# A change to a kernel

A Trainium2 kernel in raw Bass. Each change is traced through the code before it is run; then its result is given, and at the end why.

## The kernel

This version passes the check below. Parts that the changes do not touch are left out, as marked.

~~~python
from contextlib import ExitStack
import numpy as np
import concourse.bass as bass
from concourse import mybir
F32 = mybir.dt.float32
BF16 = mybir.dt.bfloat16
U32 = mybir.dt.uint32
ALU = mybir.AluOpType
ACT = mybir.ActivationFunctionType
AX = mybir.AxisListType.X
P = 128
NB = 32
# ... lines 13 to 23 left out
NH, DH = 4, 32
CH = 32
NP = NH * GB
# ... lines 27 to 31 left out
a_y/0 s_a a_ga/0 a_s0/0 a_km/0 s_m a_y/1 a_kt/0 a_err/0 a_s0/1 a_ga/1 a_km/1 a_dots/0 a_y/2 a_kt/1 s_x a_err/1 a_c/0
a_s0/2 c_v/0 a_dots/1 a_y/3 c_v/1 c_v/2 a_s1/0 a_out/0 a_ga/2 a_c/1 c_v/3 a_ga/3 a_km/2 a_y/6 a_s0/3 a_s1/1 a_y/7
a_out/1 a_km/3 a_kt/2 a_ga/6 a_kt/3 a_na/0 a_err/2 x_tr/0 a_na/1 a_dots/2 a_s0/6 a_km/6 x_v/0 a_ga/7 a_err/3 x_q/0
x_tr/1 a_s0/7 a_load/0 x_sc/0 a_kt/6 a_c/2 s_f a_dots/3 x_q/1 x_v/1 a_s1/2 x_ex/0 a_out/2 x_sc/1 a_km/7 a_c/3 x_pT/0
x_ex/1 x_pv/0 a_na/2 a_err/6 s_b1 x_pT/1 x_na/0 a_s1/3 s_w x_pv/1 x_hF/0 x_tr/2 s_b2 c_q/0 a_dots/6 a_kt/7 x_q/2 x_na/1
c_sc/0 c_ex/0 x_sc/2 a_err/7 a_out/3 x_hF/1 c_pT/0 x_ex/2 c_pv/0 c_q/1 a_c/6 a_na/3 c_sc/1 c_na/0 x_v/2 a_dots/7 s_y
s_g1 c_hF/0 x_pT/2 x_tr/3 c_w1/0 c_ex/1 a_s1/6 x_pv/2 x_q/3 x_na/2 c_ft/0 a_c/7 x_v/3 s_g2 a_out/6 x_sc/3 c_fa/0 x_hF/2
c_pT/1 a_s1/7 x_ex/3 s_g3 c_q/2 c_pv/1 a_na/6 a_out/7 c_sc/2 c_nb/0 x_pT/3 c_v/6 f_tr/0 c_na/1 s_g4 x_pv/3 f_lg/0 c_ex/2
x_tr/6 c_hF/1 f_lt/0 f_mu/0 x_na/3 f_hid.0-4/0 f_cnt/0 a_na/7 x_hF/3 x_q/6 f_hid.5/0 f_gl/0 x_tr/7 c_w1/1 c_q/3 x_sc/6
c_pT/2 c_sc/3 x_ex/6 c_ft/1 c_pv/2 f_gw/0 x_q/7 f_e.0-1/0 c_ex/3 f_e.2/0 x_sc/7 f_d.0/0 c_fa/1 f_d.1/0 x_pT/6 x_v/6
c_na/2 f_d.2/0 f_e.3/0 c_pT/3 x_ex/7 f_e.4-5/0 x_pv/6 c_pv/3 c_nb/1 f_d.3-5/0 f_tr/1 c_hF/2 f_lg/1 x_na/6 f_out/0 f_lt/1
x_v/7 c_w1/2 f_mu/1 x_pT/7 f_na/0 f_hid.0-1/1 b_tr/0 c_na/3 x_hF/6 x_pv/7 f_cnt/1 b_q/0 f_hid.2/1 f_gl/1 c_ft/2 c_hF/3
c_q/6 f_hid.3/1 b_k/0 x_na/7 b_v/0 f_gw/1 b_ks/0 c_sc/6 x_hF/7 f_hid.4/1 f_e.0/1 b_qs/0 b_vs/0 f_e.1/1 c_fa/2 c_q/7
f_hid.5/1 c_ex/6 f_d.0/1 f_e.2-3/1 f_d.1/1 c_sc/7 c_w1/3 f_e.4/1 c_nb/2 f_e.5/1 f_d.2/1 b_sh/0 c_pT/6 a_load/1 f_d.3/1
c_ft/3 b_ez/0 f_d.4-5/1 c_ex/7 f_tr/2 f_out/1 c_pv/6 b_q2/0 f_lg/2 b_k2/0 f_lt/2 c_pT/7 c_fa/3 b_ss/0 f_mu/2 c_na/6
c_v/7 f_na/1 f_hid.0/2 c_hF/6 f_hid.1/2 b_qn/0 c_pv/7 c_nb/3 c_w1/6 f_hid.2/2 b_tr/1 f_cnt/2 f_tr/3 b_vT/0 b_gg/0 c_ft/6
f_lg/3 f_gl/2 b_k/1 b_q/1 c_na/7 c_fa/6 b_fir/0 b_kk/0 f_lt/3 b_v/1 f_hid.3/2 f_hid.0/3 f_mu/3 c_hF/7 f_hid.4/2 f_gw/2
b_ag/0 f_hid.1/3 c_w1/7 b_sol/0 a_load/2 b_x.0/0 f_e.0/2 b_x.1/0 f_e.1-2/2 b_ks/1 b_x.2/0 f_cnt/3 b_x.3/0 f_e.3/2 b_qs/1
b_x.4/0 c_nb/6 b_q2/1 f_e.4/2 b_x.5/0 f_hid.5/2 f_d.0-1/2 b_k2/1 b_ss/1 b_x.6/0 f_e.5/2 f_d.2-3/2 b_x.7/0 f_d.4/2 f_gl/3
b_vs/1 b_x.8/0 f_d.5/2 f_out/2 b_x.9/0 f_hid.2/3 b_x.10/0 c_ft/7 f_gw/3 b_vT/1 b_x.11/0 c_park/6 f_e.0/3 b_sh/1 b_x.12/0
f_e.1/3 b_x.13-14/0 b_qn/1 b_x.15/0 f_e.2/3 b_x.16/0 f_na/2 b_gg/1 b_x.17-18/0 f_hid.3/3 b_tr/2 b_x.19/0 b_v/2 b_x.20/0
f_hid.4/3 b_x.21/0 b_ez/1 b_vs/2 b_x.22-23/0 b_q/2 b_x.24/0 b_k/2 b_x.25/0 c_fa/7 a_load/3 b_x.26-27/0 b_fir/1 f_d.0/3
f_e.3/3 b_x.28/0 b_kk/1 b_x.29/0 f_e.4/3 b_sh/2 b_x.30/0 f_hid.5/3 b_x.31/0 f_d.1/3 f_e.5/3 b_x.32/0 b_qs/2 f_d.2/3
b_x.33-34/0 b_ez/2 b_ks/2 b_x.35-37/0 f_d.3/3 b_ag/1 b_sol/1 f_d.4/3 b_x.38/0 b_k2/2 b_x.39/0 f_d.5/3 f_out/3
b_x.40-43/0 c_nb/7 b_x.44/0 b_vT/2 b_x.45-51/0 b_x.0/1 b_x.52/0 b_x.1/1 b_q2/2 b_x.53/0 c_park/7 b_ss/2 b_x.2/1 f_na/3
b_x.54-56/0 b_tr/3 b_x.57-60/0 b_x.3/1 b_x.61/0 b_x.4-6/1 b_xo/0 b_qn/2 b_x.7/1 b_gg/2 b_rs/0 b_v/3 b_x.8-12/1 b_q/3
b_xt/0 b_vs/3 b_x.13/1 b_rl/0 b_x.14-16/1 b_k/3 b_qs/3 b_x.17-18/1 b_fir/2 b_u.0/0 b_x.19-20/1 b_kk/2 b_p.0/0 b_ks/3
b_x.21-22/1 b_u.1/0 b_x.23-31/1 b_p.1/0 b_x.32-33/1 b_k2/3 b_q2/3 b_sh/3 b_x.34-41/1 b_ez/3 b_x.42-44/1 b_ss/3
b_x.45-49/1 b_ag/2 b_u.2/0 b_sol/2 b_x.50-51/1 b_qn/3 b_x.52-53/1 b_gg/3 b_x.54-55/1 b_vT/3 b_x.0/2 b_fir/3 b_x.1/2
# ... lines 61 to 69 left out
b_x.55-57/3 b_u.1/2 b_x.58/3 b_lt/0 b_x.59/3 b_o/1 b_x.60/3 b_p.1/2 b_x.61/3 b_xo/3 b_oT/1 b_w/0 b_rs/3 b_mx.0/0 b_oF/1
b_xt/3 b_mx.1/0 b_u.2/2 b_mx.2-3/0 b_rl/3 b_ac/0 b_p.2/2 b_ms/0 b_at/2 b_r.0/1 b_u.3/2 b_u.0/3 b_on/0 b_us/2 y_v/0 y_k/0
b_p.0/3 b_nF/0 b_o/2 b_u.1/3 b_wo/0 a_load/4 b_oT/2 b_p.1/3 b_na/0 b_r.1/1 b_u.2/3 b_oF/2 a_y/4 y_tr/0 b_p.2/3 b_lg/1
b_u.3/3 b_at/3 y_q/0 b_lt/1 a_s0/4 b_w/1 b_mx.0/1 y_sc/0 b_mx.1-2/1 b_us/3 b_mx.3/1 y_ex/0 b_r.0/2 b_ac/1 b_r.1/2 b_o/3
b_lg/2 b_ms/1 a_ga/4 a_km/4 y_pT/0 a_kt/4 b_oT/3 y_k/1 b_on/1 a_err/4 b_lt/2 y_pv/0 b_nF/1 b_oF/3 b_w/2 b_mx.0-1/2
b_wo/1 a_dots/4 b_r.0/3 y_na/0 b_na/1 b_mx.2/2 a_load/5 b_mx.3/2 a_y/5 b_ac/2 b_ms/2 a_c/4 b_r.1/3 y_tr/1 g_tr/0 b_lg/3
a_ga/5 y_q/1 g_b0/0 b_on/2 a_s1/4 g_h.0/0 a_km/5 y_sc/1 b_nF/2 g_lg/0 a_out/4 b_wo/2 a_s0/5 g_d.0/0 a_kt/5 f_load/6
y_ex/1 g_h.1/0 y_v/1 g_h.2/0 a_na/4 a_err/5 y_pT/1 g_h.3/0 b_na/2 y_pv/1 x_tr/4 b_lt/3 a_dots/5 c_v/4 y_k/2 g_d.1/0
b_w/3 y_na/1 x_v/4 g_wd/0 g_h.4/0 y_tr/2 f_tr/6 y_v/2 b_mx.0/3 a_c/5 g_d.2/0 x_q/4 g_b1/0 g_tr/1 b_mx.1/3 y_q/2 x_sc/4
b_mx.2/3 g_h.5/0 a_s1/5 y_sc/2 g_h.0/1 g_d.3/0 b_mx.3/3 y_ex/2 g_b0/1 x_ex/4 a_out/5 g_d.0/1 f_hid.0/6 g_h.1/1 y_pT/2
g_h.2/1 x_pT/4 g_h.3/1 a_na/5 g_b1/1 f_hid.1/6 c_v/5 g_b2/0 g_d.1/1 g_h.6/0 b_ac/3 x_pv/4 g_d.4/0 g_h.4/1 x_na/4 g_d.5/0
g_h.7/0 y_pv/2 x_tr/5 g_b3.0/0 g_h.8/0 x_q/5 b_ms/3 x_hF/4 x_v/5 g_b2/1 y_na/2 g_e1/0 c_q/4 x_sc/5 g_d.2/1 g_b3.0/1
x_ex/5 g_d.6/0 g_e0/0 c_sc/4 g_b3.1/0 g_lg/1 c_ex/4 g_d.7-8/0 g_b4/0 x_pT/5 g_tr/2 b_on/3 g_wd/1 y_k/3 g_h.9/0 c_pT/4
# ... lines 83 to 86 left out
g_b6/1 g_b7/0 g_b3.1/2 g_d.3/2 g_e2/0 f_mu/4 g_wd/2 y_na/3 g_d.6/1 f_hid.0/4 c_fa/5 g_h.9/1 g_b4/2 g_h.4/2 g_tr/3
g_h.5/2 g_e0/2 f_hid.1-2/4 c_nb/5 g_d.7/1 f_cnt/4 f_hid.3/4 g_b0/3 g_b5/2 f_tr/5 f_gl/4 f_hid.2/7 f_hid.4/6 g_lg/3
g_d.8/1 f_hid.4/4 f_lg/5 f_gw/4 g_st/0 g_b7/1 f_lt/5 f_hid.3/7 f_hid.0/5 f_e.0/4 f_hid.1/5 f_e.1/4 f_mu/5 f_hid.2/5
f_hid.4/7 g_b1/3 g_e2/1 f_hid.5/6 g_d.4/2 g_b6/2 g_h.6/2 f_e.2/4 g_b2/3 g_d.9/1 g_h.7/2 g_na/0 f_d.0/4 f_cnt/5 f_d.1/4
f_gl/5 f_e.3/4 g_wd/3 g_d.5/2 f_hid.5/4 g_h.0/3 f_e.4-5/4 f_d.2/4 f_gw/5 g_h.8/2 g_b7/2 f_e.0/5 f_lg/6 g_e3/1 g_e1/2
f_hid.3/5 f_d.3/4 g_st/1 f_d.4/4 f_lt/6 f_d.5/4 f_e.1/5 g_d.6/2 f_out/4 f_e.2/5 g_h.9/2 f_mu/6 g_d.7/2 g_b3.0/3
g_h.1-2/3 f_na/4 f_hid.4/5 g_d.8/2 f_e.3-4/5 b_tr/4 f_d.0/5 g_d.9/2 g_out/0 g_b3.1/3 f_cnt/6 g_e3/2 f_hid.5/5 f_gl/6
b_v/4 f_e.5/5 b_k/4 b_vs/4 f_d.1-2/5 g_na/1 g_b4/3 b_q/4 f_d.3/5 g_d.0/3 f_d.4/5 g_h.3/3 f_gw/6 f_d.5/5 g_b5/3 b_qs/4
g_e2/2 g_d.1/3 g_st/2 b_ks/4 f_e.0-1/6 b_k2/4 g_d.2/3 b_sh/4 f_lg/7 f_out/5 g_h.4/3 f_e.2/6 g_b6/3 f_e.3/6 g_h.5/3
f_d.0/6 g_d.3/3 f_na/5 f_e.4/6 f_lt/7 f_e.5/6 g_d.4-5/3 b_tr/5 f_mu/7 f_d.1-2/6 b_q2/4 g_out/1 g_h.6/3 b_v/5 f_d.3/6
b_vT/4 g_e0/3 f_d.4/6 b_ss/4 b_vs/5 f_d.5/6 b_sh/5 f_out/6 b_ez/4 g_h.7/3 g_d.6/3 g_e1/3 b_qn/4 g_na/2 g_h.8/3 f_cnt/7
b_k/5 g_out/2 b_gg/4 g_h.9/3 f_na/6 f_gl/7 b_ks/5 b_q/5 b_fir/4 g_b7/3 f_gw/7 g_e2/3 b_kk/4 f_e.0-1/7 b_qs/5 g_d.7/3
b_q2/5 b_k2/5 f_e.2-3/7 g_d.8/3 b_ag/4 g_d.9/3 b_tr/6 g_e3/3 b_vT/5 f_e.4/7 g_st/3 b_q/6 b_v/6 b_ss/5 b_sol/4 b_ez/5
b_k/6 b_x.0-1/4 b_vs/6 b_x.2-5/4 b_qn/5 b_ks/6 g_na/3 b_x.6-9/4 b_gg/5 b_x.10-14/4 b_qs/6 b_x.15-17/4 b_fir/5
b_x.18-19/4 b_kk/5 f_d.0/7 b_x.20/4 f_d.1-2/7 b_sh/6 b_x.21-28/4 b_q2/6 b_x.29/4 f_d.3/7 b_ag/5 b_k2/6 b_x.30/4
f_hid.5/7 b_x.31/4 b_ss/6 f_e.5/7 b_x.32-33/4 f_d.4/7 b_x.34/4 b_ez/6 b_x.35/4 b_sol/5 b_x.36-37/4 f_d.5/7 b_x.38/4
f_out/7 b_x.39-42/4 b_x.0/5 b_x.43-44/4 b_x.1/5 b_x.45-46/4 b_x.2/5 b_x.47/4 g_out/3 b_x.3/5 b_x.48/4 b_x.4/5 b_x.49/4
b_qn/6 b_x.50/4 b_vT/6 b_x.5/5 b_x.51/4 b_x.6/5 b_x.52/4 b_x.7/5 b_x.53/4 b_x.8/5 b_x.54/4 f_na/7 b_x.9/5 b_x.55/4
# ... lines 105 to 109 left out
b_x.9/6 b_ez/7 b_x.54/5 b_k2/7 b_x.10/6 b_x.55/5 b_x.11/6 b_x.56/5 b_x.12/6 b_x.57/5 b_x.13/6 b_x.58/5 b_x.14/6 b_x.59/5
b_x.15/6 b_x.60/5 b_ss/7 b_x.16/6 b_x.61/5 b_x.17-18/6 b_qn/7 b_x.19-20/6 b_u.2/4 b_x.21/6 b_xo/5 b_x.22-23/6 b_rs/5
# ... lines 112 to 117 left out
b_x.42-45/7 b_u.1/6 b_x.46/7 b_lt/4 b_x.47-53/7 b_w/4 b_x.54/7 b_r.0/5 b_p.1/6 b_x.55/7 b_mx.0/4 b_x.56/7 b_u.2/6
b_x.57/7 b_mx.1/4 b_x.58/7 b_mx.2/4 b_x.59/7 b_mx.3/4 b_x.60/7 b_p.2/6 b_x.61/7 b_ac/4 b_r.1/5 b_xo/7 b_u.3/6 b_ms/4
b_us/6 b_at/6 b_on/4 b_lg/5 b_rs/7 y_k/4 y_v/4 b_o/6 b_lt/5 b_xt/7 b_nF/4 b_oT/6 b_w/5 b_mx.0/5 b_rl/7 b_wo/4 b_oF/6
b_mx.1/5 b_u.0/7 b_r.0/6 b_na/4 b_p.0/7 b_mx.2-3/5 b_ac/5 b_u.1/7 b_r.1/6 b_ms/5 b_p.1/7 b_u.2/7 b_lg/6 y_tr/4 b_p.2/7
b_lt/6 b_u.3/7 b_at/7 b_us/7 y_q/4 y_k/5 y_sc/4 y_v/5 b_on/5 b_w/6 y_ex/4 b_o/7 b_mx.0/6 b_nF/5 y_pT/4 b_oT/7 b_mx.1/6
b_wo/5 y_pv/4 b_oF/7 b_mx.2-3/6 b_na/5 y_na/4 b_ac/6 b_r.0/7 b_ms/6 b_r.1/7 y_tr/5 g_tr/4 b_on/6 b_lg/7 y_q/5 g_b0/4
b_nF/6 b_lt/7 g_h.0/4 y_sc/5 g_h.1/4 b_w/7 y_ex/5 g_b1/4 b_wo/6 g_d.0/4 g_h.2/4 b_mx.0/7 y_pT/5 g_d.1/4 g_b2/4 b_na/6
g_h.3/4 b_mx.1/7 g_d.2/4 g_h.4/4 y_tr/6 y_pv/5 y_k/6 b_mx.2-3/7 y_q/6 g_d.3-4/4 g_h.5/4 y_na/5 g_b3.0/4 g_h.6/4 g_lg/4
b_ac/7 y_sc/6 b_ms/7 g_tr/5 g_b3.1/4 y_v/6 y_ex/6 g_wd/4 b_on/7 g_b0/5 g_b4/4 g_h.0/5 b_nF/7 y_pT/6 g_h.1/5 g_d.5/4
g_e0/4 b_wo/7 g_b1/5 g_b5/4 g_d.0/5 y_pv/6 y_k/7 g_d.1/5 g_b2/5 g_d.6/4 b_na/7 g_h.2/5 y_na/6 y_tr/7 g_h.3/5 g_tr/6
g_e1/4 y_q/7 g_h.0/6 g_d.2/5 g_lg/5 y_v/7 y_sc/7 g_wd/5 y_ex/7 g_b0/6 g_h.1/6 y_pT/7 g_h.2/6 g_h.7/4 g_h.4/5 y_pv/7
g_b1/6 g_b3.0/5 g_b6/4 g_b3.1/5 g_d.3/5 g_h.5/5 g_d.0/6 y_na/7 g_h.8/4 g_h.3/6 g_tr/7 g_b4/5 g_d.7/4 g_h.0-1/7 g_e0/5
g_b0/7 g_h.2/7 g_d.0/7 g_b2/6 g_h.3/7 g_b5/5 g_b7/4 g_d.1/7 g_b6/5 g_b3.0/6 g_h.6/5 g_h.4/7 g_d.2/7 g_d.1/6 g_b3.1/6
g_b1/7 g_h.5/7 g_h.9/4 g_h.4/6 g_d.4/5 g_h.7/5 g_b2/7 g_d.3/7 g_lg/6 g_d.2/6 g_e2/4 g_h.6/7 g_d.8/4 g_d.5/5 g_wd/6
g_h.5/6 g_b4/6 g_b3.0/7 g_b5/6 g_d.3/6 g_h.8/5 g_d.6/5 g_d.9/4 g_b7/5 g_b3.1/7 g_d.7/5 g_lg/7 g_e1/5 g_b6/6 g_h.9/5
g_h.6/6 g_wd/7 g_e3/4 g_e2/5 g_d.4/6 g_b7/6 g_d.8/5 g_e2/6 g_e0/6 g_h.7/6 g_d.5/6 g_st/4 g_d.9/5 g_b4/7 g_e1/6 g_d.6/6
# ... lines 134 to 172 left out
for _name, _n in (("a_y", 1), ("a_s0", 1), ("a_km", 1), ("a_kt", 1), ("a_ga", 1), ("a_err", 1), ("a_dots", 1), ("a_s1", 1), ("x_tr", 1),
                  ("x_q", 1), ("x_v", 1), ("c_v", 1), ("x_pT", 1), ("x_hF", 1), ("c_q", 1),
                  ("c_pT", 1), ("c_hF", 1), ("c_w1", 1), ("f_tr", 1), ("f_lg", 1), ("f_lt", 1), ("f_gw", 1), ("f_e", 6),
                  ("b_tr", 1), ("b_q", 1), ("b_k", 1), ("b_v", 1), ("b_ss", 1), ("b_vT", 1), ("b_qn", 1),
                  ("b_u", 4), ("b_p", 3), ("b_o", 1), ("b_oT", 1),
                  ("b_oF", 1), ("b_r", 2), ("b_lg", 1), ("b_lt", 1), ("b_mx", 4), ("b_nF", 1), ("b_wo", 1),
# ... lines 179 to 201 left out
    def wait_ge(self, sem, value):
        if value > self.seen.get(sem, 0):
            self.e.wait_ge(sem, value)
            self.seen[sem] = value
    def link(self):
        self.n += 1
        return self.done, 1
    def settle(self):
        self.wait_ge(self.done, self.n)
# ... lines 211 to 227 left out
def hd(ap):
    return ap.rearrange("p (q d) -> p q d", d=DH)
def rep(ap, n):
    return ap.unsqueeze(2).to_broadcast([ap.shape[0], ap.shape[1], n])
def rep_b(ap):
    return ap.unsqueeze(1).to_broadcast([P, GB, ap.shape[1]])
def flat(ap):
    return ap.rearrange("p a b c -> p (a b c)") if len(ap.shape) == 4 else ap.rearrange("p a b -> p (a b)")
# ... lines 236 to 240 left out
def program(nc, ctx, dram, cols, out):
# ... lines 242 to 244 left out
    def sem(name):
        if name not in sems:
            sems[name] = ctx.enter_context(nc.semaphore(name))
        return sems[name]
# ... lines 249 to 252 left out
    def slot(g, i, n=1):
        first = (g % NA * NSLOT + (i + NSLOT // 2 * (g // NA)) % NSLOT) * GT
        return pool[:, first:first + n * GT]
# ... lines 256 to 258 left out
    def rank(steps, below=99):
        at = {}
        for entry in order:
            if entry[0] in steps and entry[1] < below:
# ... lines 263 to 268 left out
    for p_ in ("l0a", "const", "rows", "once_l0", "l0x", "l0f", "l1a", "once_rows", "once_l1", "l1x", "l1f"):
        n_ = sum(width for _, width in cols[p_].values())
# ... lines 271 to 298 left out
    small = {}
    for i_ in range(NA):
# ... lines 301 to 303 left out
        for g_, own, first in ((i_, 0, 40), (i_ + NA, 800, 844)):
# ... lines 305 to 315 left out
            v_.update(carve(tile, 40, ss=(GB, NH), rr=(GB, NH), z=(GB, 8), gg=(NH, GB),
                            padj=(GB, NH), cm=(GB, NH), rq=(GB, NH), wt=(GB, 20), mq=(NP,), ms=(NP,), inverse=(GB, NH)))
# ... lines 318 to 340 left out
    def sync(e):
# ... lines 342 to 419 left out
        def b_ms(g, k):
# ... lines 421 to 428 left out
        steps = dict(c_park=c_park, f_load=f_load, b_sh=b_sh, b_ag=b_ag, b_sol=b_sol, b_xo=b_xo, b_xt=b_xt, b_rs=b_rs, b_rl=b_rl, b_ms=b_ms, g_out=g_out)
# ... lines 430 to 459 left out
        for name, k, g in order:
            if name == "a_load" and g >= NA and g not in EARLY:
                a_load(g, k)
            if name in steps:
                steps[name](g, k)
        for a in range(NA):
            o.wait_ge(sem(f"out{a}"), 16 * (NG // NA))
    def tensor(e):
# ... lines 468 to 551 left out
        def a_y(g, k):
            landed(o, "l0a")
            o.wait_ge(*loaded("xF_in", g))
            f = begin("a_y", g)
# ... lines 556 to 560 left out
        def a_s0(g, k):
            got("a_y", g)
# ... lines 563 to 590 left out
        def a_dots(g, k):
            o.wait_ge(sem("squares"), nth[g])
            f = begin("a_dots", g)
            e.matmul(f.ap[:, 0:3 * GB], ones, flat(small[g]["vec"]), start=True, stop=True).then_inc(f.filled, 1)
# ... lines 595 to 763 left out
        def b_qn(g, k):
            got("b_ss", g)
            f = begin("b_qn", g)
# ... lines 767 to 782 left out
        def by_head(step, g, i):
            heads_f = [begin(step, g, f"h{h}") for h in range(NH)]
            for b in range(GB):
                for h in range(NH):
                    r_ = slice(DH * h, DH * h + DH)
# ... lines 788 to 794 left out
        def b_p(g, k):
# ... lines 796 to 799 left out
            for b in range(GB):
                for h in range(NH):
                    q = h * GB + b
                    m = e.matmul(f.ap[CH * h:CH * h + CH, DH * b:DH * b + DH], kkt[0:CH * c, q, CH * c:CH * c + CH],
                                 hd(slot(g, 14))[0:CH * c, q, :], start=True, stop=True)
            m.then_inc(f.filled, 1)
        def b_u(g, k):
# ... lines 807 to 812 left out
            for b in range(GB):
                for h in range(NH):
                    h_, n = slice(CH * h, CH * h + CH), b * 4 + c
                    m = e.matmul(f.ap[h_, DH * b:DH * b + DH], hd(slot(g, 13))[h_, n, :], hd(slot(g, 12))[h_, c * GB + b, :],
# ... lines 817 to 821 left out
        def b_o(g, k):
# ... lines 823 to 826 left out
            for b in range(GB):
                for h in range(NH):
                    q = h * GB + b
                    m = e.matmul(f.ap[DH * h:DH * h + DH, part(b)], hd(slot(g, 14))[:, q, :], att[:, q, :], start=True, stop=True)
# ... lines 831 to 853 left out
        def b_lt(g, k):
            got("b_lg", g)
            f = begin("b_lt", g)
            e.transpose(f.ap[:, 0:P], slot(g, 15)[:, 0:P], ident).then_inc(f.filled, 1)
        def b_mx(g, k):
            got("b_fir", g, f"h{k}")
            turn(begin("b_mx", g, "s", k), slot(g, 3 + k))
# ... lines 861 to 963 left out
        steps = dict(s_a=s_a, s_x=s_x, s_b1=s_b1, s_w=s_w, s_y=s_y, s_g1=s_g1, s_g2=s_g2, s_g3=s_g3,
                     a_y=a_y, a_s0=a_s0, a_km=a_km, a_kt=a_kt, a_ga=a_ga, a_err=a_err, a_dots=a_dots, a_c=a_c, a_s1=a_s1, a_out=a_out,
# ... lines 966 to 968 left out
                     b_tr=b_tr, b_q=b_q, b_k=b_k, b_v=b_v, b_ss=b_ss, b_vT=b_vT, b_qn=b_qn, b_fir=b_fir, b_kk=b_kk,
                     b_p=b_p, b_u=b_u, b_at=b_at, b_o=b_o, b_oT=b_oT, b_oF=b_oF, b_r=b_r, b_lg=b_lg, b_lt=b_lt, b_mx=b_mx,
# ... lines 971 to 973 left out
        for name, k, g in order:
            if name in steps:
                steps[name](g, k)
    def vector(e):
        o = Own(e, sem("vector_done"))
# ... lines 979 to 999 left out
        def s_a(g, k):
# ... lines 1001 to 1012 left out
            e.tensor_tensor(t_["m0col2"], rate_rows[:, :, :], rep(hb[:, 0:2], GB), ALU.mult).then_inc(*o.link())
            o.settle()
            e.tensor_reduce(rate_bias[:, :], flat(t_["m0col2"]), AX, ALU.add).then_inc(made, 1)
# ... lines 1016 to 1027 left out
        def s_b1(g, k):
# ... lines 1029 to 1031 left out
            e.tensor_copy(flat(taps[:, 1:3, :]), f.ap[:, 0:8]).then_inc(f.emptied, 1)
            e.tensor_copy(taps[:, 0, :], wt("l1a", "q_taps")).then_inc(made, 1)
        def s_w(g, k):
# ... lines 1035 to 1038 left out
            e.tensor_copy(flat(taps_by_row[:, :, :]), f.ap[:, 0:4 * nfg]).then_inc(f.emptied, 1)
# ... lines 1040 to 1155 left out
        def a_c(g, k):
# ... lines 1157 to 1161 left out
            got(fill("a_y", g))
            e.tensor_tensor(y, y, rep(c1, HALF), ALU.mult).then_inc(*o.link())
            o.wait_ge(f.filled, f.n)
            o.settle()
            e.tensor_tensor(t, u, rep(c2, HALF), ALU.mult).then_inc(f.emptied, 1)
# ... lines 1167 to 1219 left out
        def f_lt(g, k):
# ... lines 1221 to 1235 left out
            e.scalar_tensor_tensor(out=flat(lim), in0=flat(lim), scalar=0.2, in1=flat(gap), op0=ALU.mult,
                                   op1=ALU.is_ge).then_inc(*o.link())
            e.tensor_scalar(flat(gap), flat(gap), 0.0, None, ALU.max).then_inc(sem("gap_made"), 1)
# ... lines 1239 to 1245 left out
        def f_mu(g, k):
# ... lines 1247 to 1253 left out
            e.tensor_tensor(flat(gap), flat(gap), flat(lim), ALU.mult).then_inc(*o.link())
# ... lines 1255 to 1257 left out
            e.tensor_reduce(flat(mult), gap.rearrange("p a b c -> p (a b) c"), AX, ALU.add).then_inc(*o.link())
# ... lines 1259 to 1265 left out
            e.tensor_tensor(cs[:, :, 0:3], cs[:, :, 0:3], rep(tot, 3), ALU.is_lt).then_inc(*o.link())
# ... lines 1267 to 1280 left out
            e.tensor_tensor(rw, rw, rep(tot, 8), ALU.mult).then_inc(*o.link())
        def f_cnt(g, k):
# ... lines 1283 to 1296 left out
            e.tensor_tensor(gl, gl, rep(mxe, 9), ALU.subtract).then_inc(sem("logits_made"), 1)
        def f_gl(g, k):
# ... lines 1299 to 1305 left out
            e.tensor_tensor(gl, gl, rep(mxe, 9), ALU.mult).then_inc(*o.link())
# ... lines 1307 to 1309 left out
            e.tensor_tensor(rw, rw, rep(mxe, 8), ALU.mult).then_inc(*o.link())
# ... lines 1311 to 1337 left out
        def b_qn(g, k):
            v, f = small[g], full("b_qn", g)
# ... lines 1340 to 1344 left out
        def b_gg(g, k):
            v = small[g]
            ss, z, gg, padj, cm = (v[n] for n in ("ss", "z", "gg", "padj", "cm"))
# ... lines 1348 to 1353 left out
            e.tensor_scalar(padj, z[:, :, 4:8], 0.09, 0.9, ALU.mult, ALU.add).then_inc(*o.link())
            o.settle()
            e.tensor_tensor(padj, padj, z[:, :, 4:8], ALU.mult).then_inc(*o.link())
            o.settle()
            e.tensor_scalar(cm, padj, -1.0, 1.0, ALU.mult, ALU.add).then_inc(*o.link())
        def b_kk(g, k):
            o.settle()
            for h in range(NH // 2, NH):
                f = full("b_kk", g, f"h{h}")
                e.tensor_tensor(b4(slot(g, 8 + h)), b4(f.ap), rep(small[g]["gg"][:, h, :], P), ALU.mult).then_inc(f.emptied, 1)
# ... lines 1364 to 1368 left out
            tmp = small[g]["sol_t"][:, 0:nm * ni].rearrange("p (m i) -> p m i", m=nm)
            if k == 0 and not second:
                chunked(o, g, "triangles")
                e.tensor_copy(slot(g, 12), wt("const", "unit_rows")).then_inc(*o.link())
                solving[g] = o.n
            o.wait_ge(o.done, solving[g])
            if second:
                m = e.tensor_tensor(x[:, 0:nm, k + 1:], x[:, 0:nm, k + 1:], tmp, ALU.subtract)
                if k == CH - 2:
                    m.then_inc(sem("solved"), 1)
                    return
            else:
                m = e.tensor_tensor(tmp, x[:, 0:nm, k:k + 1].to_broadcast([P, nm, ni]),
                                    a[:, k, k + 1:].unsqueeze(1).to_broadcast([P, nm, ni]), ALU.mult)
            m.then_inc(*o.link())
            solving[g] = o.n
        def b_xo(g, k):
            rhs = slot(g, 14).rearrange("p (h b d) -> p b h d", h=NH, b=GB)
            got(fill("b_vT", g))
            o.wait_ge(sem("key_norm"), g + 1)
            e.tensor_tensor(rhs, slot(g, 2).rearrange("p (b h d) -> p b h d", b=GB, h=NH),
                            small[g]["rr"].unsqueeze(3).to_broadcast([P, GB, NH, DH]), ALU.mult).then_inc(
                sem("rhs_made"), 1)
        def b_p(g, k):
            f, rest = full("b_p", g, "s", k), slot(g, 12)[:, P * (k + 1):P * (k + 2)]
            e.tensor_tensor(rest, rest, f.ap[:, 0:P], ALU.subtract).then_inc(f.emptied, 1)
        def b_u(g, k):
            f, r_ = full("b_u", g, "s", k), slice(CH * k, CH * k + CH)
            for h in range(NH // 2, NH):
                m = e.tensor_copy(slot(g, 14)[r_, part(h)], f.ap[CH * h:CH * h + CH, 0:P])
            m.then_inc(sem("u_halves"), 1)
        def b_at(g, k):
            for h in range(NH):
                f = full("b_at", g, f"h{h}")
                e.tensor_tensor(b4(slot(g, 8 + h)), b4(f.ap), rep_b(up), ALU.mult).then_inc(f.emptied, 1)
        def b_us(g, k):
            f, u = fill("b_u", g, "s", 3), hd(slot(g, 14))
            o.wait_ge(f.emptied, f.n)
            e.tensor_tensor(u, u, rep(flat(small[g]["gg"]), DH), ALU.mult).then_inc(sem("u_scaled"), 1)
        def b_oT(g, k):
            f = full("b_oT", g)
            o.wait_ge(sem("q_norm"), g + 1)
            e.tensor_tensor(hd(slot(g, 13)), hd(f.ap), rep(flat(small[g]["rq"]), DH), ALU.mult).then_inc(f.emptied, 1)
        def b_lt(g, k):
            v, f = small[g], full("b_lt", g)
            w, mq = v["wt"], v["mq"]
            w3, w4 = w.rearrange("p b (h i) -> p (b h) i", i=5), w.rearrange("p b (h i) -> p b h i", i=5)
            e.tensor_tensor(w, f.ap[:, 0:P].rearrange("p (b e) -> p b e", b=GB)[:, :, 0:20], rep_b(wt("rows", "rb2")),
                            ALU.add).then_inc(f.emptied, 1)
            got(f)
            e.tensor_tensor(w4, w4, itau[:, :].unsqueeze(1).unsqueeze(3).to_broadcast([P, GB, NH, 5]), ALU.mult).then_inc(
                *o.link())
            o.settle()
            e.tensor_reduce(mq, w3, AX, ALU.max).then_inc(*o.link())
            o.settle()
            e.tensor_tensor(w3, w3, rep(mq, 5), ALU.subtract).then_inc(sem("mix_made"), 1)
        def b_w(g, k):
            v = small[g]
            w3, mq = v["wt"].rearrange("p b (h i) -> p (b h) i", i=5), v["mq"]
            o.wait_ge(sem("mix_exp"), g + 1)
            e.tensor_reduce(mq, w3, AX, ALU.add).then_inc(*o.link())
            o.settle()
            e.reciprocal(mq, mq).then_inc(*o.link())
            o.settle()
            e.tensor_tensor(mq, mq, flat(v["cm"]), ALU.mult).then_inc(*o.link())
            o.settle()
            e.tensor_tensor(w3, w3, rep(mq, 5), ALU.mult).then_inc(*o.link())
            o.settle()
            e.tensor_tensor(hd(slot(g, 11)), hd(slot(g, 13)), rep(w3[:, :, 4], DH), ALU.mult).then_inc(*o.link())
        def halves(g, i):
            p = slot(g, i, 2).rearrange("p (q f u) -> p q f u", f=4, u=8)
            return p[:, :, 0:2, :], p[:, :, 2:4, :]
        def b_mx(g, k):
            f, shp = full("b_mx", g, "s", k), [P, NP, 4, 8]
            share = small[g]["wt"].rearrange("p b (h i) -> p (b h) i", i=5)[:, :, 0:4].unsqueeze(3).to_broadcast(shp)
            e.tensor_tensor(slot(g, 3 + k).rearrange("p (q f u) -> p q f u", f=4, u=8),
                            f.ap.rearrange("p (q f u) -> p q f u", f=4, u=8), share, ALU.mult).then_inc(f.emptied, 1)
            if k == 3:
                got(f)
                got(fill("b_mx", g, "s", 2))
# ... lines 1449 to 1461 stand in the diff
            v = small[g]
            o.wait_ge(sem("o_squared"), g + 1)
            e.tensor_reduce(v["ms"], hd(slot(g, 13)), AX, ALU.add).then_inc(*o.link())
            o.settle()
            e.tensor_scalar(v["ms"], v["ms"], 1.0 / DH, 1e-5, ALU.mult, ALU.add).then_inc(sem("o_square"), 1)
        def b_on(g, k):
            o.wait_ge(sem("o_norm"), g + 1)
            e.tensor_tensor(hd(slot(g, 11)), hd(slot(g, 11)), rep(small[g]["ms"], DH), ALU.mult).then_inc(
                sem("o_scaled"), 1)
        def b_wo(g, k):
            f = full("b_wo", g)
            e.tensor_tensor(slot(g, 0), f.ap, slot(g, 0), ALU.add).then_inc(f.emptied, 1)
            got(f)
            stats("b_wo", g, slot(g, 0))
        def y_v(g, k):
            got(fill("s_y", -1, "bo"))
            f = full("y_v", g)
            e.tensor_tensor(b4(slot(g, 5)), b4(f.ap), rep_b(bo_all[:, :]), ALU.add).then_inc(f.emptied, 1)
        def y_sc(g, k):
            v, f = small[g], full("y_sc", g)
            e.tensor_reduce(v["mx"], b4(f.ap), AX, ALU.min).then_inc(sem("y_max"), 1)
        def y_ex(g, k):
            v = small[g]
            got(fill("y_sc", g))
            e.reciprocal(v["sums"], v["sums"]).then_inc(*o.link())
        def y_pv(g, k):
            f = full("y_pv", g)
            o.settle()
            add_scaled(f, slot(g, 0), slot(g, 0), small[g]["sums"])
            got(f)
            stats("y_pv", g, slot(g, 0))
        def g_b0(g, k):
            got(fill("s_g2", -1, "bce"))
            lg = small[g]["lf"]
            for i, label in enumerate(("low", "high")):
                f, b_ = full("g_b0", g, label), slice(2 * i, 2 * i + 2)
                both = f.ap[:, 0:264].rearrange("p (b t) -> p b t", b=2)
                e.tensor_tensor(lg[:, b_, 0:4], both[:, :, P:], rbias[:, :].unsqueeze(1).to_broadcast([P, 2, 4]), ALU.add)
                e.tensor_tensor(b4(slot(g, 2))[:, b_, :], both[:, :, 0:P], bce[:, :].unsqueeze(1).to_broadcast([P, 2, P]),
                                ALU.add).then_inc(f.emptied, 1)
            got(fill("g_b0", g, "low"))
            got(f)
            stats("g_b0", g, slot(g, 2))
        def g_lg(g, k):
            v, f = small[g], fill("g_b0", g, "high")
            lg, top, wl, we, pr2 = (v[n] for n in ("lf", "top2", "wl", "we", "pr2"))
            e.memset(lg[:, :, 4:8], -BIG).then_inc(*o.link())
            o.settle()
            got(f)
            for b in range(GB):
                m = e.max(top[:, b, :], lg[:, b, :])
            m.then_inc(*o.link())
            o.settle()
            e.tensor_tensor(wl[:, :, 1:2], top[:, :, 1:2], top[:, :, 0:1], ALU.subtract).then_inc(sem("lead_made"), 1)
            for b in range(GB):
                m = e.max_index(v["idx2"][:, b, :], top[:, b, :], lg[:, b, :])
            m.then_inc(*o.link())
            o.settle()
            e.tensor_copy(v["idf2"], v["idx2"][:, :, :]).then_inc(*o.link())
            o.settle()
            iota = rep_b(wt("const", "iota", 0, 4))
            e.tensor_tensor(we, v["idf2"][:, :, 0:1].to_broadcast([P, GB, 4]), iota, ALU.is_equal)
            e.tensor_tensor(pr2, v["idf2"][:, :, 1:2].to_broadcast([P, GB, 4]), iota, ALU.is_equal).then_inc(
                sem("experts_chosen"), 1)
        def g_h(g, k):
            if k < 4:
                gated("g_h", slot(g, 4 + k % 3), g, k)
        def g_b4(g, k):
            stats("g_b4", g, full("g_b4", g).ap)
        def add_expert(g, i, f):
            o.wait_ge(f.filled, f.n)
            o.wait_ge(sem("expert_weights"), g + 1)
            if g in added:
                got(added[g])
            add_scaled(f, slot(g, 0), slot(g, 0), small[g]["we"][:, :, i])
            added[g] = f
        def g_e0(g, k):
            add_expert(g, 0, fill("g_d", g, "s", 0))
        def g_e1(g, k):
            add_expert(g, 1, fill("g_d", g, "s", 4))
# ... lines 1542 to 1548 left out
        steps = dict(s_a=s_a, s_m=s_m, s_x=s_x, s_f=s_f, s_b1=s_b1, s_w=s_w, s_b2=s_b2, s_y=s_y, s_g1=s_g1, s_g2=s_g2, s_g3=s_g3,
                     a_s0=a_s0, a_ga=a_ga, a_kt=a_kt, a_err=a_err, a_c=a_c, a_out=a_out,
                     x_sc=x_sc, x_ex=x_ex, x_pv=x_pv, c_sc=c_sc, c_ex=c_ex, c_pv=c_pv,                      c_w1=c_w1, c_ft=c_ft, c_fa=c_fa, f_hid=f_hid, f_lt=f_lt, f_mu=f_mu, f_cnt=f_cnt,
                     f_gl=f_gl, f_e=f_e, f_out=f_out, b_q=b_q, b_k=b_k, b_v=b_v, b_qn=b_qn,
                     b_kk=b_kk, b_gg=b_gg, b_x=b_x, b_xo=b_xo, b_p=b_p, b_u=b_u, b_at=b_at, b_us=b_us, b_oT=b_oT, b_lt=b_lt, b_w=b_w,
                     b_mx=b_mx, b_ac=b_ac, b_ms=b_ms, b_on=b_on, b_wo=b_wo, y_v=y_v, y_sc=y_sc, y_ex=y_ex,
                     y_pv=y_pv, g_b0=g_b0, g_lg=g_lg, g_h=g_h, s_g4=s_g4,
                     g_b4=g_b4, g_e0=g_e0, g_e1=g_e1, g_e2=g_e2, g_e3=g_e3, g_st=g_st, )
        for name, k, g in order:
            if name in steps:
                steps[name](g, k)
    def scalar(e):
# ... lines 1561 to 1586 left out
        def a_y(g, k):
            evacuate("a_y", g, 2)
# ... lines 1589 to 1612 left out
        def a_dots(g, k):
            f = full("a_dots", g)
            e.activation(flat(small[g]["dots"]), f.ap[:, 0:3 * GB], ACT.Copy).then_inc(f.emptied, 1)
# ... lines 1616 to 1678 left out
        def f_mu(g, k):
            gap = flat(small[g]["gap"])
            o.wait_ge(sem("gap_made"), g + 1)
            e.activation(gap, gap, ACT.Exp, scale=-1.0).then_inc(sem("gap_exp"), 1)
        def f_gl(g, k):
# ... lines 1684 to 1721 left out
        def b_gg(g, k):
            f, z = fill("b_qn", g), small[g]["z"]
# ... lines 1724 to 1755 left out
        def b_w(g, k):
            w = small[g]["wt"]
            o.wait_ge(sem("mix_made"), g + 1)
# ... lines 1759 to 1784 left out
        def g_wd(g, k):
# ... lines 1786 to 1835 left out
        steps = dict(a_na=a_na, x_na=x_na, c_na=c_na, c_fa=c_fa, c_nb=c_nb, f_na=f_na, b_na=b_na,
                     y_na=y_na, g_b1=g_b1, g_b5=g_b5, g_na=g_na,
                     s_b2=s_b2, a_y=a_y, a_s0=a_s0, a_ga=a_ga, a_km=a_km, a_err=a_err, a_dots=a_dots, a_s1=a_s1, x_tr=x_tr, x_q=x_q, x_v=x_v, x_ex=x_ex,
                     x_pT=x_pT, x_hF=x_hF, c_q=c_q, c_v=c_v, c_ex=c_ex, c_pT=c_pT, c_hF=c_hF, c_w1=c_w1, f_tr=f_tr, f_lg=f_lg, b_lg=b_lg,
                     f_hid=f_hid, f_mu=f_mu, f_gl=f_gl, f_gw=f_gw, b_tr=b_tr, b_q=b_q, b_k=b_k, b_v=b_v, b_ks=b_ks, b_vs=b_vs, b_k2=b_k2,
                     b_qs=b_qs, b_q2=b_q2, b_gg=b_gg, b_ss=b_ss, b_vT=b_vT, b_fir=b_fir, b_kk=b_kk, b_u=b_u,
                     b_o=b_o, b_oF=b_oF, b_r=b_r, b_w=b_w, b_ac=b_ac, b_nF=b_nF, y_k=y_k, y_tr=y_tr, y_q=y_q, y_ex=y_ex,
                     y_pT=y_pT, g_tr=g_tr, g_wd=g_wd, g_h=g_h, g_b2=g_b2, g_b3=g_b3, g_b6=g_b6)
        for name, k, g in order:
            if name in steps:
                steps[name](g, k)
    def gpsimd(e):
        o = Own(e, None)
        ended = {}
        def settle():
            for name, value in ended.items():
                o.wait_ge(sem(name), value)
        def mark(name, value):
            ended.clear()
            ended[name] = value
            return sem(name), 1
        def root(g, k, step):
# ... lines 1858 to 1862 left out
            e.tensor_scalar(r, mv[:, :, 1], eps, None, ALU.add).then_inc(*mark("variance_raised", n_var[step, 0, g]))
            settle()
            e.tensor_tensor(r, r, half[:, 0:GB], ALU.pow).then_inc(*mark("inverse_std", n_var[step, 0, g]))
            settle()
            e.tensor_tensor(nm, nm, r, ALU.mult).then_inc(*mark("mean_scaled", n_var[step, 0, g]))
        def a_y(g, k):
            sq = small[g]["sq"][0:HALF, :]
            settle()
            o.wait_ge(sem("square_sums"), nth[g])
            e.tensor_tensor(sq, sq, inv_half[0:HALF, 0:GB], ALU.pow).then_inc(*mark("square_root", nth[g]))
        def a_dots(g, k):
            v, n = small[g], 13 * nth[g] - 13
            c1, c2, nn, qq, ea, gate, dots, sq = (v[x] for x in ("c1", "c2", "nn", "qq", "ea", "gate", "dots", "mkv"))
            def step(op, i):
                op.then_inc(*mark("update_steps", n + i))
                settle()
            settle()
            f = fill("a_err", g)
            o.wait_ge(f.emptied, f.n)
            step(e.tensor_scalar(gate, gate, 0.5, 0.5, ALU.mult, ALU.add), 1)
            e.tensor_tensor(c1, ea[:, GB:], gate, ALU.mult)
            step(e.tensor_tensor(c2, gate, ea[:, 0:GB], ALU.mult), 2)
            step(e.tensor_scalar(c1, c1, 1.0, None, ALU.add), 3)
            e.tensor_tensor(nn, c1, c1, ALU.mult)
            step(e.tensor_tensor(qq, c1, c2, ALU.mult), 4)
            e.tensor_tensor(nn, nn, m0all[:, 0:1].to_broadcast([P, GB]), ALU.mult)
            e.tensor_scalar(qq, qq, 2.0, None, ALU.mult)
            o.wait_ge(sem("squares"), nth[g])
            step(e.tensor_tensor(sq, c2, c2, ALU.mult), 5)
            f = fill("a_dots", g)
            o.wait_ge(f.emptied, f.n)
            e.tensor_tensor(qq, qq, dots[:, 0, :], ALU.mult)
            step(e.tensor_tensor(gate, dots[:, 1, :], dots[:, 2, :], ALU.mult), 6)
            e.tensor_tensor(nn, nn, qq, ALU.add)
            step(e.tensor_tensor(sq, sq, gate, ALU.mult), 7)
            step(e.tensor_tensor(nn, nn, sq, ALU.add), 8)
            step(e.tensor_scalar(nn, nn, 0.0, None, ALU.max), 9)
            step(e.tensor_tensor(nn, nn, inv_half[:, 0:GB], ALU.pow), 10)
            step(e.tensor_scalar(nn, nn, 1e-6, None, ALU.add), 11)
            step(e.tensor_tensor(nn, nn, minus_one[:, :], ALU.pow), 12)
            step(e.tensor_scalar(nn, nn, 30.0, 1.0, ALU.mult, ALU.min), 13)
            e.tensor_tensor(c2, c2, v["err"], ALU.mult).then_inc(*mark("update_error", nth[g]))
            settle()
            e.tensor_tensor(c1, c1, nn, ALU.mult)
            e.tensor_tensor(c2, c2, nn, ALU.mult).then_inc(*mark("update_scaled", nth[g]))
        def f_mu(g, k):
            settle()
            o.wait_ge(sem("mask_begun"), g + 1)
            for b in range(GB):
                i = g * GB + b
                step = ("mask_made", g + 1) if b == GB - 1 else ("taken_summed", 3 * g + b + 1)
                e.tensor_tensor(carry[:, i + 1, :], carry[:, i, :], small[g]["taken"][:, b, :], ALU.add).then_inc(*mark(*step))
                settle()
        def f_gl(g, k):
            gl, top = small[g]["gl"], small[g]["top"][:, :, 0:27].rearrange("p b (i e) -> p b i e", i=3)
            settle()
            o.wait_ge(sem("shares_made"), g + 1)
            for i in range(3):
                step = ("thirds_begun", 4 * g + 2 * i + 1) if i < 2 else ("thirds_made", g + 1)
                e.tensor_copy(top[:, :, i, :], gl).then_inc(*mark(*step))
                if i < 2:
                    settle()
                    e.tensor_tensor(gl, gl, top[:, :, i, :], ALU.subtract).then_inc(*mark("thirds_begun", 4 * g + 2 * i + 2))
                    settle()
        def b_ez(g, k):
            cells = slot(g, 8, 4).rearrange("p (q t) -> p q t", t=P)[:, :, 0:3]
            settle()
            o.wait_ge(made, MADE["s_b2"])
            o.wait_ge(sem(f"shifted{g % NA}"), 64 * (g // NA + 1))
            e.tensor_tensor(cells, cells, shift_col[:, 0:3].unsqueeze(1).to_broadcast([P, NP, 3]), ALU.mult).then_inc(
                *mark("edge_zeroed", g + 1))
        def b_qn(g, k):
            v = small[g]
            settle()
            o.wait_ge(sem("key_square"), g + 1)
            e.tensor_tensor(v["rr"], v["ss"], inv_half[:, 0:NP].rearrange("p (b e) -> p b e", b=GB), ALU.pow).then_inc(
                *mark("key_norm", g + 1))
            f, rq = fill("b_qn", g), v["rq"]
            settle()
            o.wait_ge(f.emptied, f.n)
            e.tensor_tensor(rq, rq, half[:, 0:NP].rearrange("p (b e) -> p b e", b=GB), ALU.pow).then_inc(
                *mark("q_norm", g + 1))
        def b_mx(g, k):
            if k != 1:
                return
            settle()
            for i in range(2):
                f = fill("b_mx", g, "s", i)
# ... lines 1951 to 1956 stand in the diff
            o.wait_ge(sem("o_square"), g + 1)
            e.tensor_tensor(ms, ms, half[:, 0:NP], ALU.pow).then_inc(*mark("o_norm", g + 1))
        def g_wd(g, k):
            v = small[g]
            wl, we, pr2 = v["wl"], v["we"], v["pr2"]
            settle()
            o.wait_ge(sem("lead_exp"), g + 1)
            e.tensor_scalar(wl[:, :, 0:1], wl[:, :, 1:2], 1.0, None, ALU.add).then_inc(*mark("weight_steps", 4 * g + 1))
            settle()
            e.tensor_tensor(wl[:, :, 0], wl[:, :, 0], minus_one[:, :], ALU.pow).then_inc(*mark("weight_steps", 4 * g + 2))
            settle()
            o.wait_ge(sem("experts_chosen"), g + 1)
            e.tensor_tensor(wl[:, :, 1:2], wl[:, :, 1:2], wl[:, :, 0:1], ALU.mult)
            e.tensor_tensor(we, we, wl[:, :, 0:1].to_broadcast([P, GB, 4]), ALU.mult).then_inc(*mark("weight_steps", 4 * g + 3))
            settle()
# ... lines 1972 to 1978 stand in the diff
            e.memset(ap, value).then_inc(*mark("constants", i + 1))
        for name, k, g in order:
            if name in STATS:
                root(g, k, name)
            if name in steps:
                steps[name](g, k)
    with nc.Block() as block:
        block.sync(sync)
        block.tensor(tensor)
        block.vector(vector)
        block.scalar(scalar)
        block.gpsimd(gpsimd)
def _pack(inp):
    a = {k: np.asarray(v) for k, v in inp.items()}
    f = np.float32
    def col(x, n=1):
        return x.reshape(n, P).T
    def tiles(x):
        return x.reshape(-1, P, x.shape[1]).transpose(1, 0, 2).reshape(P, -1)
    t, s = np.arange(P)[:, None], np.arange(P)[None, :]
    rank = (np.arange(8)[None, :] >= np.arange(TOPK)[:, None]).astype(f).reshape(1, -1)
    expert = np.zeros((P, NHT * P), f)
    for r in range(27):
        e = r % 9
        lo = 64 * e
        expert[r, lo:lo + (64 if e < 8 else 256)] = 1.0
    const = dict(ident=np.eye(P, dtype=f), ones=np.ones((P, P), f), upto=(t <= s).astype(f),
                 cmask=np.where(s > t, f(-BIG), f(0)), rank_ge=np.repeat(rank, P, 0),
                 iota=np.repeat(np.arange(8, dtype=f)[None], P, 0),
                 unit_rows=np.repeat(np.stack([np.eye(32, dtype=f)[h::2].reshape(-1) for h in (0, 1)]), 64, 0),
                 heads=np.repeat(np.eye(NH, dtype=f), DH, 0))
    rows = dict(gate_bias=np.concatenate([a["L0_attn_eta_b"], a["L0_attn_alpha_b"], a["L0_attn_gate_b"]]),
                gamma=a["L0_xattn_gamma"], beta=a["L0_xattn_beta"],
                log_tau=a["L1_attn_log_tau"], bo=a["L1_xattn_bo"],
                ce_bo=a["L1_ffn_ce_bo"], router_b=a["L1_ffn_router_b"], load_balancer=a["L1_ffn_load_balancer"],
                id_b=a["L1_attn_id_gate_b"], rb2=a["L1_attn_router_b2"])
    once_rows = dict(k_conv=a["L1_attn_k_conv_w"].T[::-1],
                     v_conv=a["L1_attn_v_conv_w"].T[::-1])
    rows, once_rows = ({k: v.reshape(1, -1) for k, v in r.items()} for r in (rows, once_rows))
    l0a = dict(m0T=a["L0_attn_M_init"].T, w1T=a["L0_attn_vg_w1"].T, w2T=a["L0_attn_vg_w2"].T,
               eta=col(a["L0_attn_eta_w"]), alpha=col(a["L0_attn_alpha_w"]), gate=col(a["L0_attn_gate_w"]))
    x = "L0_xattn_"
    once_l0 = dict(wqT=a[x + "Wq"].T, wkT=a[x + "Wk"].T, wcqT=a[x + "Wcq"].T, wckT=a[x + "Wck"].T, expert=expert)
    l0x = dict(wv=a[x + "Wv"],
               wcv=a[x + "Wcv"], w1=a[x + "W1"], b1=col(a[x + "b1"]), gamma=col(a[x + "gamma"]),
               beta=col(a[x + "beta"]))
    x = "L0_ffn_"
    l0f = dict(router=a[x + "gate_w"].T,
               gate=np.concatenate([a[x + "dyn_gate_w"].reshape(512, P), a[x + "sh_gate_w"].reshape(256, P)]).T,
               up=np.concatenate([a[x + "dyn_up_w"].reshape(512, P), a[x + "sh_up_w"].reshape(256, P)]).T,
               down=tiles(np.concatenate([a[x + "dyn_down_w"].transpose(0, 2, 1).reshape(512, P),
                                          a[x + "sh_down_w"].transpose(0, 2, 1).reshape(256, P)])))
    x = "L1_attn_"
    fir = []
    for fi, kg in FIR_GROUPS:
        taps = a[x + f"fir_w{FIRS[fi]}"].reshape(P, FIRS[fi])[:, ::-1]
        taps = np.concatenate([taps, np.zeros((P, 4 * ((FIRS[fi] + 3) // 4) - FIRS[fi]), f)], 1)
        for c in range(4):
            fir.append(taps[32 * c:32 * c + 32, 4 * kg:4 * kg + 4].T.reshape(P, 1))
    once_l1 = dict(wq=a[x + "Wq"], wk=a[x + "Wk"], wv=a[x + "Wv"], fir=np.concatenate(fir, 1),
                   eye32=np.tile(np.eye(32, dtype=f), (4, 1)), x_wv=a["L1_xattn_Wv"], x_woT=a["L1_xattn_Wo"].T)
    l1a = dict(q_taps=a[x + "q_conv_w"][:, ::-1],
               wb_id=np.concatenate([a[x + "Wb"], a[x + "id_gate_W"]], 1), rw1=tiles(a[x + "router_W1"]),
               rb1=col(a[x + "router_b1"], 2), rw2=tiles(a[x + "router_W2"]),
               onw=np.tile(a[x + "o_norm_w"], NH).reshape(P, 1), wo=a[x + "Wo"])
    x = "L1_xattn_"
    l1x = dict(wqT=a[x + "Wq"].T, wkT=a[x + "Wk"].T, bq=col(a[x + "bq"]),
               bk=col(a[x + "bk"]), bv=col(a[x + "bv"]))
    x = "L1_ffn_"
    once_l1.update(me_eqT=a[x + "me_eq_w"].T, me_wvT=a[x + "me_wv"].T, me_woT=a[x + "me_wo"].T,
                   c1w=a[x + "me_c1w"], synT=a[x + "ce_syn_w"].T, ce_wvT=a[x + "ce_wv"].T, ce_wo=a[x + "ce_wo"])
    eb = np.zeros((P, P), f)
    for e, n in ((1, "me_c2b"), (2, "ce_gen_b"), (3, "ml_b2")):
        eb[e] = a[x + n]
    l1f = dict(router=a[x + "router_w"], sw1=a[x + "sw_w1"], sw3=a[x + "sw_w3"], sw2=tiles(a[x + "sw_w2"]),
               c2w=tiles(a[x + "me_c2w"]), me_eq_b=col(a[x + "me_eq_b"]), me_bv=col(a[x + "me_bv"]),
               me_bo=col(a[x + "me_bo"]), c1b=col(a[x + "me_c1b"], 2),
               ce_syn_b=col(a[x + "ce_syn_b"]),
               ce_bv=col(a[x + "ce_bv"]), n1g=col(a[x + "ce_n1g"]), n1b=col(a[x + "ce_n1b"]),
               f1w=a[x + "ce_f1w"], f1b=col(a[x + "ce_f1b"], 2), f2w=tiles(a[x + "ce_f2w"]),
# ... lines 2059 to 2062 left out
    for name, d in dict(const=const, rows=rows, l0a=l0a, l0x=l0x, l0f=l0f, l1a=l1a, l1x=l1x, l1f=l1f,
# ... lines 2064 to 2068 left out
        arrays[name] = np.ascontiguousarray(np.concatenate(list(d.values()), 1))
# ... lines 2070 to 2087 left out
~~~

## The check

Each version is built for the chip and then run in the instruction-level simulator with its race detector on. The run must end, and the outputs must be finite and agree with the reference within bounds. A version can fail by a data race, a semaphore race, a deadlock, NaN or inf, wrong values, a read of memory that it has not written, or a refusal by the build. The simulator fills memory that was never written with NaN and refuses most reads of bytes that still belong to an earlier tile. The race detector takes semaphore waits and drains, with what follows from them, as order. Queue order serves between TensorE's matmuls and transposes, except in the row-tile case below; on another engine it does not order a compute instruction's write after an earlier compute instruction's read, whatever the distance. It also counts as data races, when nothing orders them, two engines on one PSUM bank and 32-partition quadrant, reads included; two matmuls from different row tiles of one tiling mode into one bank and quadrant; and two Pool instructions in which different Q7 cores both read or both write the same 16 partitions, the cores being counted from each operand's start partition. A wait on an engine's compute instruction covers its earlier compute instructions. Most reads of SBUF or PSUM bytes last written under another tensor's name are refused, padding included.

## Change 1, to the kernel above

~~~diff
--- before.py
+++ after.py
@@ -1449,13 +1449,13 @@
                 low, high = halves(g, 5)
                 e.tensor_tensor(low, low, high, ALU.add).then_inc(*o.link())
         def b_ac(g, k):
-            acc, t = slot(g, 11), slot(g, 13)
-            e.tensor_tensor(hd(t), hd(slot(g, 2)), rep(flat(small[g]["padj"]), DH), ALU.mult).then_inc(*o.link())
-            o.settle()
-            e.tensor_tensor(acc, acc, t, ALU.add).then_inc(*o.link())
+            acc = slot(g, 11)
+            o.settle()
             o.wait_ge(sem("paths_summed"), g + 1)
             p = slot(g, 3, 4).rearrange("p (r q f u) -> p r q f u", q=NP, f=4, u=8)
-            e.tensor_tensor(slot(g, 12).rearrange("p (q r u) -> p r q u", r=4, u=8), p[:, :, :, 0, :], p[:, :, :, 1, :], ALU.add).then_inc(*o.link())
+            e.tensor_tensor(slot(g, 12).rearrange("p (q r u) -> p r q u", r=4, u=8), p[:, :, :, 0, :], p[:, :, :, 1, :], ALU.add)
+            o.wait_ge(sem("values_passed"), g + 1)
+            e.tensor_tensor(acc, acc, slot(g, 2), ALU.add).then_inc(*o.link())
             o.settle()
             e.tensor_tensor(acc, acc, slot(g, 12), ALU.add).then_inc(sem("o_summed"), 1)
         def b_ms(g, k):
@@ -1951,6 +1951,12 @@
                 o.wait_ge(f.emptied, f.n)
             p = slot(g, 3, 2).rearrange("p (q f u) -> p q f u", f=4, u=8)
             e.tensor_tensor(p[:, :, 0:2, :], p[:, :, 0:2, :], p[:, :, 2:4, :], ALU.add).then_inc(*mark("paths_summed", g + 1))
+        def b_lt(g, k):
+            values = hd(slot(g, 2))
+            settle()
+            o.wait_ge(sem("mix_made"), g + 1)
+            e.tensor_tensor(values, values, rep(flat(small[g]["padj"]), DH), ALU.mult).then_inc(
+                *mark("values_passed", g + 1))
         def b_ms(g, k):
             ms = small[g]["ms"]
             settle()
@@ -1972,7 +1978,7 @@
             e.tensor_tensor(pr2, pr2, wl[:, :, 1:2].to_broadcast([P, GB, 4]), ALU.mult).then_inc(*mark("weight_steps", 4 * g + 4))
             settle()
             e.tensor_tensor(we, we, pr2, ALU.add).then_inc(*mark("expert_weights", g + 1))
-        steps = dict(a_y=a_y, a_dots=a_dots, f_mu=f_mu, f_gl=f_gl, b_ez=b_ez, b_qn=b_qn, b_mx=b_mx, b_ms=b_ms, g_wd=g_wd)
+        steps = dict(a_y=a_y, a_dots=a_dots, f_mu=f_mu, f_gl=f_gl, b_ez=b_ez, b_qn=b_qn, b_lt=b_lt, b_mx=b_mx, b_ms=b_ms, g_wd=g_wd)
         for i, (ap, value) in enumerate(((half[:, :], -0.5), (inv_half[:, :], 0.5), (carry[:, 0, :], 0.0), (minus_one[:, :], -1.0),
                                          *((small[i_]["top"], 0.0) for i_ in range(NA)))):
             settle()
~~~

### Trace

1. The hunks, in order.
 - Vector `b_ac`: the product `slot 2 * padj` into slot 13 and its add are removed. An opening `o.settle()` is kept. The slot 12 sum loses its `link()`. A new wait on `values_passed` comes before `acc += slot(g, 2)`.
 - Pool: a new `b_lt` scales slot 2 in place by `padj`, waits on `mix_made` and increments `values_passed`.
 - Pool `steps`: gains `b_lt=b_lt`. No PSUM, tag or DMA is touched.

2. Shapes and legality of the Pool multiply. `hd(slot(g, 2))` gives [128, q, 32]. `b_xo` views the same slot as `"p (b h d)"` with b = GB, h = NH, d = DH, so q = b*NH + h. `padj` is carved as (GB, NH), `flat` gives that same q, and `rep(..., DH)` broadcasts it over d. This is the view that the removed vector line used, so each value meets its own factor. All three operands are in SBUF (the slot pool and the `small` tile), and the Trainium skill denies Pool only PSUM. A Pool `tensor_tensor` with mult and a broadcast operand already stands in `b_ez`. Output and in0 are one access pattern, element for element, so the in-place form is safe.

3. Does Pool read slot 2 before it is written? The fill `b_vT` is evacuated, and `b_xo` on Vector runs `got(fill("b_vT", g))` before it reads `slot(g, 2)`. Vector `b_lt/g` comes later in `order` for every group with both entries printed: `b_xo/0` before `b_lt/0`, `b_xo/3` before `b_lt/3`, `b_xo/5` before `b_lt/5`, `b_xo/7` before `b_lt/7`. Vector's `b_lt` ends with `.then_inc(sem("mix_made"), 1)`, and Pool waits `o.wait_ge(sem("mix_made"), g + 1)`. The evacuation is therefore ordered before the Pool read through Vector.

4. Is the in-place write early for another reader of slot 2? The printed reader is `b_xo`, which forms `rhs` in slot 14 from slot 2 and must see unscaled values. It is a Vector instruction ahead of the `mix_made` increment, and a wait on an engine's compute instruction covers its earlier compute instructions, so this write after read is ordered. `b_mx` works on slots 3 to 6, `b_p`, `b_u` and `b_o` on 12 to 14 and `att`, and `b_lt` on Tensor reads slot 15. A reader of slot 2 between `b_lt` and `b_ac` could only stand in left-out lines, such as some sync transfers; no printed line names one.

5. `padj` itself. `b_gg` on Vector makes it in two linked instructions, with a settle between them and then `cm` made from the finished value. All stand in Vector's stream before `b_lt/g` (`b_gg/0` well before `b_lt/0`, `b_gg/7` before `b_lt/7`). The `mix_made` wait covers them. Vector's `b_lt` writes only `wt` and `mq`, separate entries of the same carve. Later users of those columns on Vector follow `b_ac`, which has waited for the Pool instruction.

6. Semaphore counts. `mix_made` rises by one per group on Vector, with `b_lt/0`, 1, 2, ..., 7 in that sequence. For g = 0 Pool wants 1, for g = 3 it wants 4, for g = 7 it wants 8; the scalar `b_w` waits on the same counter the same way. `values_passed` has a single incrementing instruction per group: 1 at g = 0, 5 at g = 4, 8 at g = 7. Vector waits for g + 1. No clear is printed and the incrementing engine is unique, so different engines' increments cannot meet one wait. `mark` replaces `ended`, so the next Pool step's `settle()` waits for exactly this instruction.

7. Can Pool block the others in a circle? Pool `b_lt/g` waits on the same order entry of Vector. That entry waits on Tensor's `b_lt/g` fill, which waits on `b_lg/g`. Nothing there asks for a Pool step later in `order`. Vector's `b_ac/g` comes after: `b_lt/0 ... b_w/0 ... b_mx.2-3/0 ... b_ac/0`, and `b_lt/7 ... b_w/7 ... b_ac/7`. Pool's `b_mx` at k = 1 comes between and waits on earlier `b_mx` fills. Each wait points backwards in a shared order or to a same-entry chain without a return, so no cycle appears.

8. Vector `b_ac`, first settle. It waits `done >= o.n`. This covers the linked write of slot 11 in `b_w`, the linked sum of `halves(g, 5)` in `b_mx` k = 3, and everything earlier on Vector. Slots 3 and 4 come from Pool under `paths_summed`. The four-slot read `p[:, :, :, 0, :]` and `p[:, :, :, 1, :]` therefore has both producers behind waits.

9. Is the unlinked slot 12 sum left unordered before its read? It is followed by `tensor_tensor(acc, acc, slot(g, 2), ...)` with `link()`, then `o.settle()`. The wait on the second instruction covers the first under the check's rule, so `acc += slot 12` reads a finished slot. The two adds between settles share no written bytes: one writes slot 12 and reads 3 to 6, the other writes 11 and reads 11 and 2. They need no order between themselves. Slot 12's older readers on Tensor faced the same write before; the chain `b_u` to `u_halves`, then `b_oT` and `b_w`, still lies ahead of it, and the removed block held no cross-engine wait.

10. Slot 13 loses a writer. `b_w` reads slot 13, and `b_ms` later reads it after `o_squared`. The scalar `b_ac` that writes the squares is left out; its natural input is `o_summed`, whose increment is still on the last add. Vector's `b_w` read is ahead of that increment, and was settled at step 8. No line consumed `t` outside `b_ac`.

11. Values. Before: (acc + padj*v) + paths. After: (acc + padj*v) + paths, with the product made on another engine. The addition order is unchanged, and the group's slot 2 is scaled once, since `b_lt` runs once per group. The next printed write of slot 2, in `g_b0`, is on Vector behind `o_summed` and the later residual chain.

12. Pool neighbours. The full-partition operands start at the same partition as the other Pool steps' operands, so each Q7 core stays on its own 16 partitions. `settle()` stands first in `b_lt` and in the following `b_mx`, `b_ms` and `root` users.

13. Weighing. One more semaphore name is taken; the skill gives 256 per core and the kernel's total cannot be formed from the printed lines. The riskiest access is Pool's in-place write of slot 2 against `b_xo`'s read, closed by `o.wait_ge(sem("mix_made"), g + 1)`. The return hand-over is closed by `values_passed`. The forecast is that the version passes.

Verdict before the run: it passes the check (chance of passing: 90 in 100).

### Result

The version passed the check.

## Why change 1 passed

A near version failed with a data race:

~~~text
RaceCondition: Single-core race (core 0)
READ(pool) without proper synchronization with prior op WRITE(pool) which is DVE instruction #1146, but this READ is only synchronized with DVE instructions through #1145.
Prior Instruction I-8576 : DVE TensorTensor wait:S[bank3_emptied]>=47 out=[dt.float32@pool_set+2560:[[32768, 128], [32, 32], [1, 16]]] in=[dt.float32@pool_set+2560:[[32768, 128], [32, 32], [1, 16]], dt.float32@pool_set+2576:[[32768, 128], [32, 32], [1, 16]]] op=AluOpType.add  update:S[vector_done]++1
[cut]
~~~

From that version to this one:

~~~diff
--- before.py
+++ after.py
@@ -1451,9 +1451,10 @@
         def b_ac(g, k):
             acc = slot(g, 11)
+            o.settle()
+            o.wait_ge(sem("paths_summed"), g + 1)
+            p = slot(g, 3, 4).rearrange("p (r q f u) -> p r q f u", q=NP, f=4, u=8)
+            e.tensor_tensor(slot(g, 12).rearrange("p (q r u) -> p r q u", r=4, u=8), p[:, :, :, 0, :], p[:, :, :, 1, :], ALU.add)
             o.wait_ge(sem("values_passed"), g + 1)
             e.tensor_tensor(acc, acc, slot(g, 2), ALU.add).then_inc(*o.link())
-            o.wait_ge(sem("paths_summed"), g + 1)
-            p = slot(g, 3, 4).rearrange("p (r q f u) -> p r q f u", q=NP, f=4, u=8)
-            e.tensor_tensor(slot(g, 12).rearrange("p (q r u) -> p r q u", r=4, u=8), p[:, :, :, 0, :], p[:, :, :, 1, :], ALU.add).then_inc(*o.link())
             o.settle()
             e.tensor_tensor(acc, acc, slot(g, 12), ALU.add).then_inc(sem("o_summed"), 1)
~~~

The easiest place to break is the four-slot read in Vector's `b_ac`. `slot(g, 3, 4)` includes slots 5 and 6, whose folded half `b_mx` writes at k = 3 with `e.tensor_tensor(low, low, high, ALU.add).then_inc(*o.link())`, only just earlier on the same engine. `paths_summed` covers Pool's fold of slots 3 and 4, not this one. The opening `o.settle()` waits for the linked add and keeps the read right.

In the near version `b_ac` did not settle before that read. Its waits were `values_passed` and `paths_summed`, and `settle()` came only afterwards. The message names the earlier write: an in-place DVE add at `pool_set+2560` with 32 by 16 elements, #1146, while the read was ordered only through #1145. Its shape and operands are those of the `halves(g, 5)` add; the reader is cut off, and is likely the slot 12 sum. The kernel before the change was protected by the `o.settle()` between the product and its add, removed with that block.

The rule comes from the check and the message: Vector queue order does not order a read after a write. The Trainium skill's VectorE page agrees, having measured stale same-engine reads on trn2.

The Pool hand-over holds by `mix_made` before and `values_passed` after.

The trace in hindsight. The forecast was right. Step 8 decided it: it names the linked `halves(g, 5)` sum and the settle that covers it. Step 1 is false where it says "An opening `o.settle()` is kept": the old settle stood after the product, and the diff removes it there and adds one at the opening. Steps 4, 9, 10 and 11 lean in part on left-out lines: other readers of slot 2, the slot 12 chain on other engines, the scalar `b_ac`, and the later writers of slot 2. The pass settles these doubts for the simulator, along with the count of semaphores in step 13.

To carry over. When a removed computation takes a same-engine wait with it, list every later read that wait covered: in `b_ac` the settle for a dropped product also ordered the previous step's in-place sum before the four-slot read.
